# A change to a kernel

A Trainium2 kernel in Tile. Each change is traced through the code before it is run; then its result is given, and at the end why.

## The inputs

From the reference program:

~~~python
kernel_name = 'mk_gps_d1_gnn_r16_cd2c35'
~~~

The reference program's inputs, by name, type and shape:

~~~text
x: float32 [625, 1024]
src: int32 [20000]
dst: int32 [20000]
L0_gnn_W_self0: float32 [1024, 1024]
L0_gnn_W_neigh0: float32 [1024, 1024]
L0_gnn_b0: float32 [1024]
L0_gnn_W_self1: float32 [1024, 1024]
L0_gnn_W_neigh1: float32 [1024, 1024]
L0_gnn_b1: float32 [1024]
L0_mix_Wq: float32 [1024, 1024]
L0_mix_Wk: float32 [1024, 1024]
L0_mix_Wv: float32 [1024, 1024]
L0_mix_Wo: float32 [1024, 1024]
L0_mix_bo: float32 [1024]
L0_ffn_router_w: float32 [1024, 8]
L0_ffn_w1: float32 [8, 1024, 1024]
L0_ffn_w2: float32 [8, 1024, 1024]
L0_ffn_shared_gate_up: float32 [1024, 2048]
L0_ffn_shared_down: float32 [1024, 1024]
L0_ffn_shared_gate_w: float32 [1024, 1]
~~~

## The kernel

This version passes the check below.

~~~python
from contextlib import ExitStack
import concourse.bass as bass
import concourse.tile as tile
from concourse import mybir
from concourse.bass import ds
from concourse._compat import with_exitstack
from concourse.masks import make_identity
F32 = mybir.dt.float32
F32R = mybir.dt.float32r
F16 = mybir.dt.float16
BF16 = mybir.dt.bfloat16
I32 = mybir.dt.int32
U32 = mybir.dt.uint32
AF = mybir.ActivationFunctionType
ALU = mybir.AluOpType
AX = mybir.AxisListType
N = 625
T = 125
NT = N // T
NP = N + 1
D = 1024
KT = D // 128
E = 20000
SUB = 5
NSUB = E // (T * SUB)
GS = 6
HW = 313
NE = 8
CAP = 256
OVB = 6
ROWS = NE * CAP + OVB * 128
PARTS = ((0, 314), (314, 312))
EPS = 1e-5
MAGIC = 1.5 * 2.0 ** 23
@with_exitstack
def gps_layer(ctx: ExitStack, tc: tile.TileContext, x, src, dst,
              ws0, wn0, b0, ws1, wn1, b1, wq, wk, wv, wo, bo,
              router_w, w1, w2, sgu, sdown, sgw, out):
    nc = tc.nc
    const = ctx.enter_context(tc.tile_pool(name="const", bufs=1))
    big = ctx.enter_context(tc.tile_pool(name="big", bufs=6))
    wts = ctx.enter_context(tc.tile_pool(name="wts", bufs=3))
    tmp = ctx.enter_context(tc.tile_pool(name="tmp", bufs=3))
    small = ctx.enter_context(tc.tile_pool(name="small", bufs=4))
    psum = ctx.enter_context(tc.tile_pool(name="psum", bufs=8, space=bass.MemoryType.PSUM))
    dram = ctx.enter_context(tc.tile_pool(name="dram", bufs=1, space=bass.MemoryType.DRAM))
    def slot_t(name, dt=F32R):
        t = big.tile([128, KT, NP], dt, name=name, tag="big")
        return t
    def slot_n(name, dt=F32):
        t = big.tile([128, NT, D], dt, name=name, tag="big")
        return t
    def bank(name="ps"):
        return psum.tile([128, 512], F32, name=name, tag="ps")
    def split(srcap, hi, lo, eng=None):
        nc.scalar.copy(hi, srcap)
        (eng or nc.vector).tensor_sub(lo, srcap, hi.bitcast(F32))
    class Stream:
        def __init__(self, ahead, pool=wts, tag="wraw", pair=None):
            self.pool, self.tag, self.pair, self.ready = pool, tag, pair, []
            self.todo, self.loaded, self.ahead, self.raw = [], 0, ahead, {}
            self.used = 0
            self.stop = None
        def add(self, ap):
            self.todo.append(ap)
        def load(self, upto):
            while self.loaded < min(upto, len(self.todo), self.stop or upto):
                ap = self.todo[self.loaded]
                r = self.pool.tile([128, D], F32, name="wraw", tag=self.tag)
                v = r.rearrange("p (a b) -> p a b", b=ap.shape[2])
                nc.sync.dma_start(v, ap)
                self.raw[self.loaded] = r
                self.loaded += 1
        def next(self, eng=None):
            if self.ready:
                return self.ready.pop(0)
            i = self.used
            self.used += 1
            self.load(max(i + self.ahead, i + 1))
            ap = self.todo[i]
            r = self.raw.pop(i)
            if self.pair is not None:
                hi, lo = self.pair[:, i % 2, 0, :], self.pair[:, i % 2, 1, :]
            else:
                hi = wts.tile([128, D], F32R, name="whi", tag="whi")
                lo = wts.tile([128, D], F32R, name="wlo", tag="wlo")
            split(r, hi, lo, eng)
            b = ap.shape[2]
            return (hi.rearrange("p (a b) -> p a b", b=b), lo.rearrange("p (a b) -> p a b", b=b))
    st = Stream(3)
    def cols_ap(w, o):
        return w.rearrange("(k p) n -> p k n", p=128)[:, :, o * 128:(o + 1) * 128]
    def rows_ap(w, half, u):
        return w.rearrange("(k p) n -> p k n", p=128)[:, 2 * u:2 * u + 2, half * 512:(half + 1) * 512]
    def pair_aps(w):
        v = w.rearrange("(k p) n -> p k n", p=128)
        return [v[:, 4 * g:4 * g + 4, q * 256:(q + 1) * 256] for q in range(4) for g in range(2)]
    def add_ws(w, base=0):
        for o in range(KT):
            st.add(cols_ap(w, base + o))
    def add_ts(w):
        for half in range(2):
            for u in range(4):
                st.add(rows_ap(w, half, u))
    add_ws(wk)
    add_ts(wq)
    add_ts(wv)
    add_ts(wo)
    add_ts(wn0)
    add_ws(ws0)
    add_ts(wn1)
    add_ts(ws1)
    for o in range(KT):
        st.add(cols_ap(sgu, o))
        st.add(cols_ap(sgu, KT + o))
    for e in range(NE):
        for a in pair_aps(w1[e]):
            st.add(a)
        add_ts(w2[e])
    st.stop = len(st.todo)
    add_ts(sdown)
    def ts_half(xh, xl, accs, first=True, last=True, step=None):
        for u in range(4):
            wh, wl = st.next()
            for t in range(NT):
                c = slice(t * T, (t + 1) * T)
                for k in range(2):
                    kt = 2 * u + k
                    f = first and kt == 0
                    s = last and kt == KT - 1
                    nc.tensor.matmul(accs[t][:T, :], xh[:, kt, c], wh[:, k, :], start=f, stop=False)
                    nc.tensor.matmul(accs[t][:T, :], xh[:, kt, c], wl[:, k, :], start=False, stop=False)
                    nc.tensor.matmul(accs[t][:T, :], xl[:, kt, c], wh[:, k, :], start=False, stop=s)
            if step:
                step(u)
    def ws_tile(xh, xl, accs, parts, last=True, w=None, step=None):
        wh, wl = w or st.next()
        for kt in range(KT):
            for (c0, n), ps in zip(parts, accs):
                c = slice(c0, c0 + n)
                s = last and kt == KT - 1
                nc.tensor.matmul(ps[:, :n], wh[:, kt, :], xh[:, kt, c], start=kt == 0, stop=False)
                nc.tensor.matmul(ps[:, :n], wh[:, kt, :], xl[:, kt, c], start=False, stop=False)
                nc.tensor.matmul(ps[:, :n], wl[:, kt, :], xh[:, kt, c], start=False, stop=s)
            if step:
                step()
    ident = const.tile([128, 128], F32, name="ident")
    make_identity(nc, ident)
    iota = const.tile([128, N], F16, name="iota")
    nc.gpsimd.iota(iota, pattern=[[1, N]], base=0, channel_multiplier=0,
                   allow_small_or_imprecise_dtypes=True)
    ones = const.tile([128, 128], F32, name="ones")
    nc.vector.memset(ones, 1.0)
    eps = const.tile([128, 1], F32, name="eps")
    nc.vector.memset(eps, EPS)
    mid = const.tile([128, 1], F32, name="mid")
    nc.vector.memset(mid, -2000.0 / 4096.0)
    edges = big.tile([128, 4, SUB * T], F32, name="edges", tag="big")
    ei = big.tile([128, 2, SUB * T], I32, name="ei", tag="big")
    nc.sync.dma_start(ei[:NSUB, 0, :], src.rearrange("(p c) -> p c", p=NSUB))
    nc.sync.dma_start(ei[:NSUB, 1, :], dst.rearrange("(p c) -> p c", p=NSUB))
    nc.vector.tensor_copy(edges[:NSUB, 0:2, :], ei[:NSUB])
    edt = const.tile([128, 2 * SUB, NSUB], F32, name="edt")
    sval = const.tile([128, SUB, NSUB], F32, name="sval")
    pse = bank("psed").rearrange("p (a b) -> p a b", b=NSUB)
    for i in range(2 * SUB):
        nc.tensor.transpose(pse[:T, i, :], edges[:NSUB, i // SUB, (i % SUB) * T:(i % SUB + 1) * T],
                            ident[:NSUB, :NSUB])
    nc.vector.tensor_copy(edt[:T], pse[:T, :2 * SUB, :])
    esrc, edst = edt[:T, :SUB, :], edt[:T, SUB:, :]
    nc.vector.tensor_scalar(sval[:T], esrc, float(HW), None, op0=ALU.is_ge)
    nc.vector.scalar_tensor_tensor(esrc, sval[:T], -float(HW), esrc, op0=ALU.mult, op1=ALU.add)
    nc.vector.tensor_scalar(sval[:T], sval[:T], 4095.0, 1.0, op0=ALU.mult, op1=ALU.add)
    ext = const.tile([32, 8], F32, name="ext")
    nc.vector.reduce_max(ext[:NSUB, 0:1], edges[:NSUB, 1, :], axis=AX.X)
    nc.vector.tensor_reduce(ext[:NSUB, 1:2], edges[:NSUB, 1, :], axis=AX.X, op=ALU.min)
    nc.vector.tensor_scalar(ext[:NSUB, 2:4], ext[:NSUB, 0:2], float(T), None, op0=ALU.is_ge)
    for j in range(2, NT):
        nc.vector.scalar_tensor_tensor(ext[:NSUB, 2:4], ext[:NSUB, 0:2], float(j * T), ext[:NSUB, 2:4],
                                       op0=ALU.is_ge, op1=ALU.add)
    nc.vector.tensor_tensor(ext[:NSUB, 4:5], ext[:NSUB, 2:3], ext[:NSUB, 3:4], op=ALU.not_equal)
    nc.vector.scalar_tensor_tensor(ext[:NSUB, 5:6], ext[:NSUB, 4:5], float(NT), ext[:NSUB, 2:3],
                                   op0=ALU.mult, op1=ALU.max)
    psl = bank("pssel")
    nc.tensor.transpose(psl[:1, :NSUB], ext[:NSUB, 5:6], ident[:NSUB, :NSUB])
    sel = const.tile([1, NSUB], I32, name="sel")
    nc.vector.tensor_copy(sel, psl[:1, :NSUB])
    zeros = const.tile([128, 128], F16, name="zeros")
    nc.vector.memset(zeros, 0.0)
    def layernorm(xt, yt):
        stt = small.tile([128, 2, 6], F32, name="bnst")
        for h in range(2):
            nc.vector.bn_stats(stt[:T, h, :], xt[:, h * 512:(h + 1) * 512])
        mv = small.tile([128, 2], F32, name="mv")
        nc.vector.bn_aggr(mv[:T], stt[:T])
        a = small.tile([128, 1], F32, name="lna")
        nc.vector.tensor_scalar(a[:T], mv[:T, 1:2], EPS, None, op0=ALU.add)
        y = small.tile([128, 1], F32, name="lny")
        nc.scalar.activation(y[:T], a[:T], AF.Sqrt)
        nc.vector.reciprocal(y[:T], y[:T])
        z = small.tile([128, 1], F32, name="lnz")
        nc.vector.scalar_tensor_tensor(z[:T], y[:T], y[:T, 0:1], a[:T], op0=ALU.mult, op1=ALU.mult)
        nc.vector.tensor_scalar(z[:T], z[:T], -0.5, 1.5, op0=ALU.mult, op1=ALU.add)
        nc.vector.tensor_mul(y[:T], y[:T], z[:T])
        nc.vector.tensor_scalar(yt, xt, mv[:T, 0:1], y[:T, 0:1], op0=ALU.subtract, op1=ALU.mult)
    def to_t(nat, t, hi, lo):
        for g in range(2):
            ps = bank("pst").rearrange("p (a b) -> p a b", b=128)
            for k in range(4):
                kt = 4 * g + k
                nc.tensor.transpose(ps[:, k, :T], nat[:, kt * 128:(kt + 1) * 128], ident[:T, :T])
            split(ps[:, :, :T], hi[:, 4 * g:4 * g + 4, t * T:(t + 1) * T],
                  lo[:, 4 * g:4 * g + 4, t * T:(t + 1) * T])
    def pad(*tiles):
        for t in tiles:
            nc.vector.memset(t[:, :, N:NP].bitcast(F32), 0.0)
    def recip(dsttile, a, scratch):
        nc.vector.reciprocal(dsttile, a)
        nc.vector.scalar_tensor_tensor(scratch, dsttile, -1.0, a, op0=ALU.mult, op1=ALU.mult)
        nc.vector.tensor_scalar(scratch, scratch, 2.0, None, op0=ALU.add)
        nc.vector.tensor_mul(dsttile, dsttile, scratch)
    at_ctx = ExitStack()
    atp = at_ctx.enter_context(tc.tile_pool(name="atp", bufs=1))
    ath = atp.tile([128, NT, NP], F32R, name="ath")
    atl = atp.tile([128, NT, NP], F32R, name="atl")
    araw = slot_n("araw")
    hotb = big.tile([128, 2 * SUB, N + HW], F16, name="hotb", tag="big")
    pa, counted = [], [None]
    def one_hots(u):
        for i in range(SUB):
            ohd, ohs = hotb[:T, u % 2 * SUB + i, :N], hotb[:T, u % 2 * SUB + i, N:]
            nc.vector.tensor_scalar(ohd, iota[:T], edst[:, i, u:u + 1], None, op0=ALU.is_equal)
            nc.vector.tensor_scalar(ohs, iota[:T, :HW], esrc[:, i, u:u + 1], sval[:T, i, u:u + 1],
                                    op0=ALU.is_equal, op1=ALU.mult)
    def count(u):
        if u % GS == 0:
            pa[:] = [bank("pa") for _ in range(NT)]
            for j in range(NT):
                nc.tensor.matmul(pa[j][:T, :HW], zeros[:T, :T], iota[:T, :HW], start=True, stop=False)
        v = nc.tensor.value_load(sel[0:1, u:u + 1], min_val=0, max_val=NT)
        for arm in tc.Switch({mybir.EngineType.PE: v}, NT + 1):
            for i in range(SUB):
                h = hotb[:T, u % 2 * SUB + i, :]
                for j in range(NT) if arm == NT else (arm,):
                    nc.tensor.matmul(pa[j][:T, :HW], h[:, j * T:(j + 1) * T], h[:, N:], start=False, stop=False)
        if u % GS == GS - 1 or u == NSUB - 1:
            for j in range(NT):
                nc.tensor.matmul(pa[j][:T, :HW], zeros[:T, :T], iota[:T, :HW], start=False, stop=True)
            for j in range(NT):
                ct = tmp.tile([128, 2, HW], F32, name="ct", tag="tmp")
                c1, c0 = ct[:T, 0, :], ct[:T, 1, :]
                nc.scalar.activation(c1, pa[j][:T, :HW], AF.Identity, bias=mid[:T], scale=2.0 ** -12)
                nc.vector.tensor_scalar(c1, c1, MAGIC, MAGIC, op0=ALU.add, op1=ALU.subtract)
                a0, a1 = araw[:T, j, :HW], araw[:T, j, HW:NP]
                if u < GS:
                    nc.vector.scalar_tensor_tensor(a0, c1, -4096.0, pa[j][:T, :HW], op0=ALU.mult, op1=ALU.add)
                    nc.gpsimd.tensor_copy(a1, c1)
                else:
                    nc.vector.scalar_tensor_tensor(c0, c1, -4096.0, pa[j][:T, :HW], op0=ALU.mult, op1=ALU.add)
                    nc.gpsimd.tensor_add(a0, a0, c0)
                    counted[0] = nc.gpsimd.tensor_add(a1, a1, c1)
    xnh, xnl = slot_t("xnh"), slot_t("xnl")
    pad(xnh, xnl)
    xts = big.tile([128, NT, D], F32, name="xts", tag="big")
    for t in range(NT):
        nc.sync.dma_start(xts[:T, t, :], x[t * T:(t + 1) * T, :])
    for t in range(NT):
        xt = xts[:, t, :]
        layernorm(xt[:T], xt[:T])
        to_t(xt[:T], t, xnh, xnl)
        if t == 0:
            one_hots(0)
    knat = slot_n("knat")
    ksum = const.tile([128, KT], F32, name="ksum")
    krs = const.tile([128, KT], F32, name="krs")
    kscr = const.tile([128, KT], F32, name="kscr")
    kqb = big.tile([128, 8, 640], F32, name="kqb", tag="big")
    def keys_back(o):
        ke = kqb[:, o % 3, :N]
        for t0, n in ((0, 3), (3, 2)):
            ps = bank("pskt").rearrange("p (a b) -> p a b", b=128)
            for t in range(n):
                nc.tensor.transpose(ps[:T, t, :], ke[:, (t0 + t) * T:(t0 + t + 1) * T], ident)
            nc.scalar.copy(knat[:T, t0:t0 + n, o * 128:(o + 1) * 128], ps[:T, :n, :])
    def keys_exp(o):
        ke = kqb[:, o % 3, :N]
        mx = small.tile([128, 2], F32, name="mx")
        nc.vector.reduce_max(mx[:, 0:1], ke, axis=AX.X)
        nc.vector.tensor_scalar(mx[:, 1:2], mx[:, 0:1], -1.0, None, op0=ALU.mult)
        nc.scalar.activation(ke, ke, AF.Exp, bias=mx[:, 1:2], accum_out=ksum[:, o:o + 1])
    wk_now, kps = [None, None], [None]
    def keys_step(s):
        o, i, h = s // 4, s // 2 % 2, s % 2
        if i == 0 and h == 0:
            wk_now[0] = wk_now[1] or st.next()
        if i == 1 and h == 0 and o < KT - 1:
            wk_now[1] = st.next(nc.gpsimd)
        if h == 0:
            kps[0] = bank("psk")
        wh, wl = wk_now[0]
        c0, n = PARTS[i]
        c, ps = slice(c0, c0 + n), kps[0]
        for kt in range(4 * h, 4 * h + 4):
            nc.tensor.matmul(ps[:, :n], wh[:, kt, :], xnh[:, kt, c], start=kt == 0, stop=False)
            nc.tensor.matmul(ps[:, :n], wh[:, kt, :], xnl[:, kt, c], start=False, stop=False)
            nc.tensor.matmul(ps[:, :n], wl[:, kt, :], xnh[:, kt, c], start=False, stop=kt == KT - 1)
        if h == 1:
            n = min(n, N - c0)
            nc.scalar.copy(kqb[:, o % 3, c0:c0 + n], ps[:, :n])
    for u in range(NSUB):
        if u + 1 < NSUB:
            one_hots(u + 1)
        if u >= 2 and (u - 2) % 4 == 3:
            keys_exp((u - 2) // 4)
        if u >= 4 and (u - 4) % 4 == 3:
            keys_back((u - 4) // 4)
        keys_step(u)
        count(u)
    keys_exp(KT - 1)
    def mean_counts():
        for j in range(NT):
            dg = small.tile([128, 4], F32, name="dg")
            nc.vector.reduce_sum(dg[:T, 0:1], araw[:T, j, :N], axis=AX.X)
            nc.vector.tensor_scalar(dg[:T, 1:2], dg[:T, 0:1], 1.0, None, op0=ALU.max)
            recip(dg[:T, 2:3], dg[:T, 1:2], dg[:T, 3:4])
            nc.vector.tensor_scalar(araw[:T, j, :N], araw[:T, j, :N], dg[:T, 2:3], None, op0=ALU.mult)
    def adjacency():
        for j in range(NT):
            for s0, n in ((0, 3), (3, 2)):
                ps = bank("psat").rearrange("p (a b) -> p a b", b=128)
                for s in range(n):
                    nc.tensor.transpose(ps[:T, s, :T], araw[:T, j, (s0 + s) * T:(s0 + s + 1) * T], ident[:T, :T])
                c = slice(j * T, (j + 1) * T)
                split(ps[:T, :n, :T], ath[:T, s0:s0 + n, c], atl[:T, s0:s0 + n, c])
        for a in (ath, atl):
            nc.vector.memset(a[:T, :, N:NP].bitcast(F32), 0.0)
    xsd = dram.tile([ROWS, D], F32, name="xsd")
    ysd = dram.tile([ROWS, D], F32, name="ysd")
    zt = const.tile([128, 256], F32, name="zt")
    nc.gpsimd.memset(zt, 0.0)
    zrows = [(xsd, r) for r in range(0, ROWS, 256)] + [(ysd, r) for r in range(NE * CAP, ROWS, 256)]
    with tc.issue_after(counted[0].ins):
        for buf, r in zrows:
            nc.gpsimd.dma_start(buf[r:r + 256, :].rearrange("(p a) (c d) -> p (a c) d", p=128, d=256),
                                zt[:, None, :].to_broadcast([128, 8, 256]))
    qt = slot_t("qt", F32)
    def queries_back(half, t, q):
        qf = q.rearrange("p h d -> p (h d)")
        pt = bank("psqt").rearrange("p (a b) -> p a b", b=128)
        for k in range(4):
            nc.tensor.transpose(pt[:, k, :T], qf[:T, k * 128:(k + 1) * 128], ident[:T, :T])
        nc.scalar.copy(qt[:, 4 * half:4 * half + 4, t * T:(t + 1) * T], pt[:, :, :T])
    def queries(half, accs):
        for t in range(NT):
            ps = accs[t][:T, :].rearrange("p (h d) -> p h d", d=64)
            q = kqb[:, 3 + t, :512].rearrange("p (h d) -> p h d", d=64)
            qm = small.tile([128, 3, 8], F32, name="qm")
            nc.vector.reduce_max(qm[:T, 0, :], ps, axis=AX.X)
            nc.vector.tensor_tensor(q[:T], ps, qm[:T, 0, :, None].to_broadcast([T, 8, 64]), op=ALU.subtract)
            nc.scalar.activation(q[:T], q[:T], AF.Exp)
            nc.vector.reduce_sum(qm[:T, 0, :], q[:T], axis=AX.X)
            recip(qm[:T, 1, :], qm[:T, 0, :], qm[:T, 2, :])
            nc.vector.tensor_tensor(q[:T], q[:T], qm[:T, 1, :, None].to_broadcast([T, 8, 64]), op=ALU.mult)
            yield half, t, q
    accs = [bank("psq") for _ in range(NT)]
    ts_half(xnh, xnl, accs, step=lambda u: keys_back(KT - 1) if u == 1 else None)
    back = iter(list(queries(0, accs)))
    accs = [bank("psq") for _ in range(NT)]
    ts_half(xnh, xnl, accs, step=lambda u: [queries_back(*a) for a in (next(back, None), next(back, None)) if a])
    back = iter(list(queries(1, accs)))
    mean_counts()
    vnat = slot_n("vnat")
    for half in range(2):
        accs = [bank("psv") for _ in range(NT)]
        ts_half(xnh, xnl, accs,
                step=lambda u: [queries_back(*a) for a in (next(back, None), next(back, None)) if a])
        if half == 0:
            adjacency()
        for t in range(NT):
            (nc.scalar.copy if t % 2 else nc.vector.tensor_copy)(
                vnat[:T, t, half * 512:(half + 1) * 512], accs[t][:T, :])
    recip(krs, ksum, kscr)
    nc.vector.tensor_scalar(krs, krs, 0.125, None, op0=ALU.mult)
    cbd = const.tile([128, KT, 128], F32, name="cbd", tag="shared")
    nc.gpsimd.memset(cbd, 0.0)
    for o in range(KT):
        ps = bank("psc")
        for t in range(NT):
            c = slice(o * 128, (o + 1) * 128)
            nc.tensor.matmul(ps[:, :128], knat[:T, t, c], vnat[:T, t, c], start=t == 0, stop=t == NT - 1)
        for h in range(2):
            r = slice(h * 64, (h + 1) * 64)
            nc.vector.tensor_scalar(cbd[r, o, r], ps[r, r], krs[r, o:o + 1], None, op0=ALU.mult)
    aoh, aol = slot_t("aoh"), slot_t("aol")
    for o in range(KT):
        for c0, n in PARTS:
            n = min(n, N - c0)
            ps = bank("psa")
            nc.tensor.matmul(ps[:, :n], cbd[:, o, :], qt[:, o, c0:c0 + n], start=True, stop=True)
            split(ps[:, :n], aoh[:, o, c0:c0 + n], aol[:, o, c0:c0 + n])
    bsum = const.tile([128, D], F32, name="bsum", tag="shared")
    btmp = tmp.tile([128, D], F32, name="btmp", tag="tmp")
    nc.gpsimd.dma_start(bsum[:T], b1[None, :].to_broadcast([T, D]))
    nc.gpsimd.dma_start(btmp[:T], bo[None, :].to_broadcast([T, D]))
    nc.gpsimd.tensor_add(bsum[:T], bsum[:T], btmp[:T])
    accd = dram.tile([N, D], F32, name="accd")
    for half in range(2):
        hs = slice(half * 512, (half + 1) * 512)
        accs = [bank("pso") for _ in range(NT)]
        ts_half(aoh, aol, accs)
        for t in range(NT):
            xr = tmp.tile([128, 512], F32, name="xr", tag="tmp")
            nc.gpsimd.dma_start(xr[:T], x[t * T:(t + 1) * T, hs])
            nc.gpsimd.tensor_add(xr[:T], xr[:T], bsum[:T, hs])
            nc.vector.tensor_add(xr[:T], accs[t][:T, :], xr[:T])
            nc.gpsimd.dma_start(accd[t * T:(t + 1) * T, hs], xr[:T])
    b0n = const.tile([KT, 128], F32, name="b0n")
    nc.gpsimd.dma_start(b0n, b0.rearrange("(k p) -> k p", p=128))
    b0t = const.tile([128, KT], F32, name="b0t")
    psb = bank("psb")
    nc.tensor.transpose(psb[:, :KT], b0n, ident[:KT, :KT])
    nc.vector.tensor_copy(b0t, psb[:, :KT])
    def neighbours(xh, xl, gh, gl):
        for half in range(2):
            hs = slice(half * 512, (half + 1) * 512)
            accs = [bank("psg") for _ in range(NT)]
            ts_half(xh, xl, accs)
            for t in range(NT):
                split(accs[t][:T, :], gh[:T, t, hs], gl[:T, t, hs])
    g0h, g0l = slot_n("g0h", F32R), slot_n("g0l", F32R)
    neighbours(xnh, xnl, g0h, g0l)
    hth, htl = slot_t("hth"), slot_t("htl")
    pad(hth, htl)
    for o in range(KT):
        accs = [bank("psh") for _ in PARTS]
        ws_tile(xnh, xnl, accs, PARTS, last=False)
        fo = slice(o * 128, (o + 1) * 128)
        for (c0, n), ps in zip(PARTS, accs):
            c = slice(c0, c0 + n)
            for s in range(NT):
                nc.tensor.matmul(ps[:, :n], g0h[:T, s, fo], ath[:T, s, c], start=False, stop=False)
                nc.tensor.matmul(ps[:, :n], g0h[:T, s, fo], atl[:T, s, c], start=False, stop=False)
                nc.tensor.matmul(ps[:, :n], g0l[:T, s, fo], ath[:T, s, c], start=False, stop=s == NT - 1)
            n = min(n, N - c0)
            c = slice(c0, c0 + n)
            hr = tmp.tile([128, 314], F32, name="hr", tag="tmp")
            nc.scalar.activation(hr[:, :n], ps[:, :n], AF.Relu, bias=b0t[:, o:o + 1])
            split(hr[:, :n], hth[:, o, c], htl[:, o, c])
    g1h, g1l = slot_n("g1h", F32R), slot_n("g1l", F32R)
    neighbours(hth, htl, g1h, g1l)
    x2 = slot_n("x2")
    for half in range(2):
        hs = slice(half * 512, (half + 1) * 512)
        accs = [bank("psx") for _ in range(NT)]
        ts_half(hth, htl, accs, last=False)
        for t in range(NT):
            c = slice(t * T, (t + 1) * T)
            ps = accs[t][:T, :]
            for s in range(NT):
                nc.tensor.matmul(ps, ath[:T, s, c], g1h[:T, s, hs], start=False, stop=False)
                nc.tensor.matmul(ps, atl[:T, s, c], g1h[:T, s, hs], start=False, stop=False)
                nc.tensor.matmul(ps, ath[:T, s, c], g1l[:T, s, hs], start=False, stop=s == NT - 1)
            nc.gpsimd.dma_start(x2[:T, t, hs], accd[c, hs])
            nc.vector.tensor_add(x2[:T, t, hs], ps, x2[:T, t, hs])
    at_ctx.close()
    xfh, xfl = slot_t("xfh"), slot_t("xfl")
    pad(xfh, xfl)
    late = ctx.enter_context(tc.tile_pool(name="late", bufs=1))
    rwf = late.tile([128, KT, 10], F32, name="rwf")
    nc.gpsimd.memset(rwf, 0.0)
    nc.gpsimd.dma_start(rwf[:, :, 0:NE], router_w.rearrange("(k p) e -> p k e", p=128))
    nc.gpsimd.dma_start(rwf[:, :, NE:NE + 1], sgw.rearrange("(k p) e -> p k e", p=128))
    rwh = late.tile([128, KT, 10], F32R, name="rwh")
    rwl = late.tile([128, KT, 10], F32R, name="rwl")
    split(rwf, rwh, rwl)
    xfn = slot_n("xfn")
    sth = stl = None
    lgt = late.tile([16, NP], F32, name="lgt")
    def logits():
        for c0, n in PARTS:
            ps = bank("psr")
            c = slice(c0, c0 + n)
            for kt in range(KT):
                nc.tensor.matmul(ps[:10, :n], rwh[:, kt, :], xfh[:, kt, c], start=kt == 0, stop=False)
                nc.tensor.matmul(ps[:10, :n], rwh[:, kt, :], xfl[:, kt, c], start=False, stop=False)
                nc.tensor.matmul(ps[:10, :n], rwl[:, kt, :], xfh[:, kt, c], start=False, stop=kt == KT - 1)
            nc.vector.tensor_copy(lgt[:10, c], ps[:10, :n])
    SPARTS = ((0, 3 * T - 1), (3 * T - 1, NP - 3 * T + 1))
    def shared_mul(o, g, u):
        for i, (c0, n) in enumerate(SPARTS):
            n = min(n, N - c0)
            sx = tmp.tile([128, 3 * T], F32, name="sgt", tag="tmp")
            nc.scalar.activation(sx[:, :n], g[i][:, :n], AF.Silu)
            nc.vector.tensor_mul(sx[:, :n], sx[:, :n], u[i][:, :n])
            split(sx[:, :n], sth[:, o, c0:c0 + n], stl[:, o, c0:c0 + n])
    for t in range(NT):
        layernorm(x2[:T, t, :], xfn[:T, t, :])
        to_t(xfn[:T, t, :], t, xfh, xfl)
        if t == 2:
            wg, wu = st.next(), st.next()
            ga, up = [bank("psga")], [bank("psup")]
            ws_tile(xfh, xfl, ga, SPARTS[:1], w=wg)
            ws_tile(xfh, xfl, up, SPARTS[:1], w=wu)
    ga.append(bank("psga"))
    up.append(bank("psup"))
    ws_tile(xfh, xfl, ga[1:], SPARTS[1:], w=wg)
    ws_tile(xfh, xfl, up[1:], SPARTS[1:], w=wu)
    logits()
    sth, stl = slot_t("sth"), slot_t("stl")
    shared_mul(0, ga, up)
    it8 = late.tile([128, NE], F32, name="it8")
    nc.gpsimd.iota(it8, pattern=[[1, NE]], base=0, channel_multiplier=0,
                   allow_small_or_imprecise_dtypes=True)
    e256 = late.tile([128, NE], F32, name="e256")
    nc.vector.tensor_scalar(e256, it8, float(CAP), None, op0=ALU.mult)
    onesb = late.tile([128, 128], BF16, name="onesb")
    nc.vector.memset(onesb, 1.0)
    before = late.tile([128, 128], BF16, name="before")
    jp = late.tile([128, 128], F32, name="jp")
    nc.gpsimd.iota(jp, pattern=[[1, 128]], base=0, channel_multiplier=-1,
                   allow_small_or_imprecise_dtypes=True)
    nc.vector.tensor_scalar(before, jp, 0.0, None, op0=ALU.is_gt)
    def rt(name, *shape, dt=F32):
        return late.tile([128, *shape], dt, name=name)
    bc = lambda ap, n: ap[:, :, None].to_broadcast([T, NT, n])
    b8 = lambda ap: ap[:, None, :].to_broadcast([T, NT, NE])
    for o in range(1, KT):
        if o == 2:
            lg = rt("lg", NT, 10)
            pst = bank("pslt").rearrange("p (t e) -> p t e", e=32)
            for t in range(NT):
                nc.tensor.transpose(pst[:T, t, :10], lgt[:10, t * T:(t + 1) * T], ident[:10, :10])
            nc.vector.tensor_copy(lg[:T], pst[:T, :NT, :10])
            pm, pq, pscr = rt("pm", NT), rt("pq", NT), rt("pscr", NT)
            prob = rt("prob", NT, NE)
            nc.vector.reduce_max(pm[:T], lg[:T, :, :NE], axis=AX.X)
            nc.vector.tensor_tensor(prob[:T], lg[:T, :, :NE], bc(pm[:T], NE), op=ALU.subtract)
            nc.scalar.activation(prob[:T], prob[:T], AF.Exp)
            nc.vector.reduce_sum(pm[:T], prob[:T], axis=AX.X)
            recip(pq[:T], pm[:T], pscr[:T])
            nc.vector.tensor_tensor(prob[:T], prob[:T], bc(pq[:T], NE), op=ALU.mult)
            sg = rt("sg", NT)
            nc.scalar.activation(sg[:T], lg[:T, :, NE], AF.Sigmoid)
            top = rt("top", NT, 8)
            topi = rt("topi", NT, 8, dt=U32)
            for t in range(NT):
                nc.vector.max(top[:T, t, :], prob[:T, t, :])
                nc.vector.max_index(topi[:T, t, :], top[:T, t, :], prob[:T, t, :])
            tif = rt("tif", NT, 2)
            nc.vector.tensor_copy(tif[:T], topi[:T, :, 0:2])
            oh = [rt(f"oh{k}", NT, NE) for k in range(2)]
            for k in range(2):
                nc.vector.tensor_tensor(oh[k][:T], b8(it8[:T]), bc(tif[:T, :, k], NE), op=ALU.is_equal)
            hot = rt("hot", NT, NE, dt=BF16)
            nc.vector.tensor_add(hot[:T], oh[0][:T], oh[1][:T])
        if o == 3:
            psn = bank("psn").rearrange("p (t e) -> p t e", e=NE)
            for t in range(NT + 1):
                for s in range(min(t, NT)):
                    nc.tensor.matmul(psn[:, t, :] if t == NT else psn[:T, t, :],
                                     onesb[:T, :] if t == NT else onesb[:T, :T], hot[:T, s, :],
                                     start=s == 0, stop=t == NT and s == NT - 1)
                if t < NT:
                    nc.tensor.matmul(psn[:T, t, :], before[:T, :T], hot[:T, t, :], start=t == 0, stop=True)
            rk = rt("rk", NT + 1, NE)
            nc.vector.tensor_copy(rk[:T], psn[:T, :NT + 1, :])
            cnt = rk[:T, NT, :]
            ovn, ovt = rt("ovn", NE), rt("ovt", NE)
            nc.vector.tensor_scalar(ovn[:T], cnt, float(CAP), None, op0=ALU.is_gt)
            for m in range(1, 3):
                nc.vector.scalar_tensor_tensor(ovn[:T], cnt, float(CAP + 128 * m), ovn[:T], op0=ALU.is_gt, op1=ALU.add)
            ovb = rt("ovb", NE + 1)
            nc.vector.memset(ovb, 0.0)
            for e in range(NE):
                nc.vector.tensor_add(ovb[:T, e + 1:e + 2], ovb[:T, e:e + 1], ovn[:T, e:e + 1])
            nc.vector.tensor_scalar(ovt[:T], ovb[:T, :NE], 128.0, float(NE * CAP - CAP), op0=ALU.mult, op1=ALU.add)
            nc.vector.tensor_sub(ovt[:T], ovt[:T], e256[:T])
            sm, sl = rt("sm", NT, NE), rt("sl", NT, NE)
            nc.vector.tensor_scalar(sm[:T], rk[:T, :NT, :], float(CAP), None, op0=ALU.is_ge)
            nc.vector.tensor_tensor(sm[:T], sm[:T], b8(ovt[:T]), op=ALU.mult)
            nc.vector.tensor_add(sm[:T], sm[:T], rk[:T, :NT, :])
            nc.vector.tensor_tensor(sm[:T], sm[:T], b8(e256[:T]), op=ALU.add)
            slot = [rt(f"slot{k}", NT, dt=I32) for k in range(2)]
            slf = rt("slf", NT)
            for k in range(2):
                nc.vector.tensor_mul(sl[:T], sm[:T], oh[k][:T])
                nc.vector.reduce_sum(slf[:T], sl[:T], axis=AX.X)
                nc.vector.tensor_copy(slot[k][:T], slf[:T])
            oe, oi = rt("oe", OVB), rt("oi", OVB + 1, dt=I32)
            for j in range(OVB):
                nc.vector.tensor_scalar(ovn[:1], ovb[:1, 1:], float(j), None, op0=ALU.is_le)
                nc.vector.reduce_sum(oe[:1, j:j + 1], ovn[:1], axis=AX.X)
            nc.vector.tensor_scalar(oi[:1, :OVB], oe[:1], float(NE - 1), None, op0=ALU.min)
            nc.vector.tensor_copy(oi[:1, OVB:], ovb[:1, NE:])
            for t in range(NT):
                for k in range(2):
                    nc.gpsimd.indirect_dma_start(
                        out=xsd[:, :], out_offset=bass.IndirectOffsetOnAxis(ap=slot[k][:T, t:t + 1], axis=0),
                        in_=xfn[:T, t, :], in_offset=None)
        ga = [bank("psga") for _ in SPARTS]
        ws_tile(xfh, xfl, ga, SPARTS)
        up = [bank("psup") for _ in SPARTS]
        ws_tile(xfh, xfl, up, SPARTS)
        shared_mul(o, ga, up)
    def expert_load(row, blocks):
        xb = late.tile([128, 2, D], F32, name="xb")
        for b in range(blocks):
            nc.gpsimd.dma_start(xb[:, b, :], xsd[ds(row + b * 128, 128), :])
        return xb
    def expert_in(xb, blocks):
        xs = big.tile([128, 2, KT, 128 * blocks], F32R, name="xs", tag="big")
        for b in range(blocks):
            for g in range(2):
                ps = bank("psxt").rearrange("p (a b) -> p a b", b=128)
                for k in range(4):
                    nc.tensor.transpose(ps[:, k, :], xb[:, b, (4 * g + k) * 128:(4 * g + k + 1) * 128], ident)
                split(ps, xs[:, 0, 4 * g:4 * g + 4, b * 128:(b + 1) * 128],
                      xs[:, 1, 4 * g:4 * g + 4, b * 128:(b + 1) * 128])
        return xs
    def expert(row, blocks, xs, nxt, between=None):
        w = 128 * blocks
        he = big.tile([128, 2, KT, w], F32R, name="he", tag="big")
        for q in range(KT // 2):
            ps = [bank("pse") for _ in range(2)]
            for g in range(2):
                wh, wl = nxt()
                for a in range(2):
                    for k in range(4):
                        kt = 4 * g + k
                        c = slice(a * 128, (a + 1) * 128)
                        nc.tensor.matmul(ps[a][:, :w], wh[:, k, c], xs[:, 0, kt, :], start=kt == 0, stop=False)
                        nc.tensor.matmul(ps[a][:, :w], wh[:, k, c], xs[:, 1, kt, :], start=False, stop=False)
                        nc.tensor.matmul(ps[a][:, :w], wl[:, k, c], xs[:, 0, kt, :], start=False, stop=kt == KT - 1)
            s = tmp.tile([128, 2, w], F32, name="set", tag="tmp")
            for a in range(2):
                nc.scalar.activation(s[:, a, :], ps[a][:, :w], AF.Silu)
            split(s, he[:, 0, 2 * q:2 * q + 2, :], he[:, 1, 2 * q:2 * q + 2, :])
        r = between() if between else None
        for half in range(2):
            hs = slice(half * 512, (half + 1) * 512)
            accs = [bank("psy") for _ in range(blocks)]
            for u in range(4):
                wh, wl = nxt()
                for b in range(blocks):
                    c = slice(b * 128, (b + 1) * 128)
                    for k in range(2):
                        kt = 2 * u + k
                        nc.tensor.matmul(accs[b], he[:, 0, kt, c], wh[:, k, :], start=kt == 0, stop=False)
                        nc.tensor.matmul(accs[b], he[:, 0, kt, c], wl[:, k, :], start=False, stop=False)
                        nc.tensor.matmul(accs[b], he[:, 1, kt, c], wh[:, k, :], start=False, stop=kt == KT - 1)
            for b in range(blocks):
                y = tmp.tile([128, 512], F32, name="y", tag="tmp")
                nc.vector.tensor_copy(y, accs[b])
                nc.gpsimd.dma_start(ysd[ds(row + b * 128, 128), hs], y)
        return r
    xs = expert_in(expert_load(0, 2), 2)
    for e in range(NE):
        last = e == NE - 1
        xb = None if last else expert_load((e + 1) * CAP, 2)
        xs = expert(e * CAP, 2, xs, st.next, None if last else lambda: expert_in(xb, 2))
    st.stop = None
    st.load(st.used + 3)
    st.ready = [st.next(), st.next()]
    n_over = nc.values_load(oi[0:1, OVB:OVB + 1], min_val=0, max_val=OVB)
    with tc.For_i(0, n_over, 1) as j:
        ej = nc.values_load(oi[0:1, ds(j, 1)], min_val=0, max_val=NE - 1)
        row = NE * CAP + j * 128
        ovw = big.tile([128, 2, 2, D], F32R, name="ovw", tag="big")
        ov = Stream(1, tag="tmp", pool=tmp, pair=ovw)
        for a in pair_aps(w1[ds(ej, 1)].rearrange("e k n -> (e k) n")):
            ov.add(a)
        for half in range(2):
            for u in range(4):
                ov.add(rows_ap(w2[ds(ej, 1)].rearrange("e k n -> (e k) n"), half, u))
        expert(row, 1, expert_in(expert_load(row, 1), 1), ov.next)
    ys = [slot_n(f"ys{k}") for k in range(2)]
    for t in range(NT):
        for k in range(2):
            nc.gpsimd.indirect_dma_start(
                out=ys[k][:T, t, :], out_offset=None, in_=ysd[:, :],
                in_offset=bass.IndirectOffsetOnAxis(ap=slot[k][:T, t:t + 1], axis=0))
    for half in range(2):
        hs = slice(half * 512, (half + 1) * 512)
        accs = [bank("psz") for _ in range(NT)]
        ts_half(sth, stl, accs)
        for t in range(NT):
            o = x2[:T, t, hs]
            for k in range(2):
                nc.vector.scalar_tensor_tensor(o, ys[k][:T, t, hs], top[:T, t, k:k + 1], o, op0=ALU.mult, op1=ALU.add)
            nc.vector.scalar_tensor_tensor(o, accs[t][:T, :], sg[:T, t:t + 1], o, op0=ALU.mult, op1=ALU.add)
            nc.sync.dma_start(out[t * T:(t + 1) * T, hs], o)
_INS = ['x', 'src', 'dst', 'L0_gnn_W_self0', 'L0_gnn_W_neigh0', 'L0_gnn_b0', 'L0_gnn_W_self1',
        'L0_gnn_W_neigh1', 'L0_gnn_b1', 'L0_mix_Wq', 'L0_mix_Wk', 'L0_mix_Wv', 'L0_mix_Wo', 'L0_mix_bo',
        'L0_ffn_router_w', 'L0_ffn_w1', 'L0_ffn_w2', 'L0_ffn_shared_gate_up', 'L0_ffn_shared_down',
        'L0_ffn_shared_gate_w']
_OUTS = [((N, D), 'float32')]
def kernel(**inputs):
    import numpy as _np
    import concourse.bacc as _bacc
    import concourse.tile as _tile
    from concourse import mybir as _mybir
    from concourse.bass_utils import run_bass_kernel_spmd as _run
    nc = _bacc.Bacc("TRN2", target_bir_lowering=False, num_devices=1)
    arrays, args = {}, []
    for name in _INS:
        a = _np.ascontiguousarray(inputs[name])
        arrays[f"in_{name}_dram"] = a
        args.append(nc.dram_tensor(f"in_{name}_dram", a.shape, _mybir.dt.from_np(a.dtype), kind="ExternalInput").ap())
    for i, (shape, dtype) in enumerate(_OUTS):
        dt = _mybir.dt.from_np(_np.dtype(dtype))
        args.append(nc.dram_tensor(f"out_{i}_dram", shape, dt, kind="ExternalOutput").ap())
    with _tile.TileContext(nc) as tc:
        gps_layer(tc, *args)
    r = _run(nc, [arrays], core_ids=[0])
    got = tuple(r.results[0][f"out_{i}_dram"] for i in range(len(_OUTS)))
    return got[0]
~~~

## The check

Each version is built for the chip and then run in the instruction-level simulator with its race detector on. The run must end, and the outputs must be finite and agree with the reference within bounds. A version can fail by a data race, a semaphore race, a deadlock, NaN or inf, wrong values, a read of memory that it has not written, or a refusal by the build. The simulator fills memory that was never written with NaN and refuses most reads of bytes that still belong to an earlier tile. Tile gives a tile its slot at its first write; tiles of one tag take their slots in the order in which the code first writes them, while other ready work may be reordered; a deadlock over slots is found when the kernel is built.

## Change 1, to the kernel above

~~~diff
--- before.py
+++ after.py
@@ -24,6 +24,7 @@
 SUB = 5
 NSUB = E // (T * SUB)
 GS = 6
+NG = -(-NSUB // GS)
 HW = 313
 NE = 8
 CAP = 256
@@ -149,12 +150,55 @@
     iota = const.tile([128, N], F16, name="iota")
     nc.gpsimd.iota(iota, pattern=[[1, N]], base=0, channel_multiplier=0,
                    allow_small_or_imprecise_dtypes=True)
-    ones = const.tile([128, 128], F32, name="ones")
-    nc.vector.memset(ones, 1.0)
-    eps = const.tile([128, 1], F32, name="eps")
-    nc.vector.memset(eps, EPS)
     mid = const.tile([128, 1], F32, name="mid")
-    nc.vector.memset(mid, -2000.0 / 4096.0)
+    nc.gpsimd.memset(mid, MAGIC)
+    umid = const.tile([128, 1], F32, name="umid")
+    nc.gpsimd.memset(umid, -MAGIC)
+    def layernorm(xt, yt, eng=None):
+        stt = small.tile([128, 2, 6], F32, name="bnst")
+        for h in range(2):
+            nc.vector.bn_stats(stt[:T, h, :], xt[:, h * 512:(h + 1) * 512])
+        mv = small.tile([128, 2], F32, name="mv")
+        nc.vector.bn_aggr(mv[:T], stt[:T])
+        a = small.tile([128, 1], F32, name="lna")
+        nc.vector.tensor_scalar(a[:T], mv[:T, 1:2], EPS, None, op0=ALU.add)
+        y = small.tile([128, 1], F32, name="lny")
+        nc.scalar.activation(y[:T], a[:T], AF.Sqrt)
+        nc.vector.reciprocal(y[:T], y[:T])
+        z = small.tile([128, 1], F32, name="lnz")
+        nc.vector.scalar_tensor_tensor(z[:T], y[:T], y[:T, 0:1], a[:T], op0=ALU.mult, op1=ALU.mult)
+        nc.vector.tensor_scalar(z[:T], z[:T], -0.5, 1.5, op0=ALU.mult, op1=ALU.add)
+        nc.vector.tensor_mul(y[:T], y[:T], z[:T])
+        if eng is None:
+            nc.vector.tensor_scalar(yt, xt, mv[:T, 0:1], y[:T, 0:1], op0=ALU.subtract, op1=ALU.mult)
+        else:
+            nc.vector.scalar_tensor_tensor(z[:T], mv[:T, 0:1], -1.0, y[:T], op0=ALU.mult, op1=ALU.mult)
+            nc.scalar.activation(yt, xt, AF.Identity, bias=z[:T], scale=y[:T])
+    def to_t(nat, t, hi, lo):
+        for g in range(2):
+            ps = bank("pst").rearrange("p (a b) -> p a b", b=128)
+            for k in range(4):
+                kt = 4 * g + k
+                nc.tensor.transpose(ps[:, k, :T], nat[:, kt * 128:(kt + 1) * 128], ident[:T, :T])
+            split(ps[:, :, :T], hi[:, 4 * g:4 * g + 4, t * T:(t + 1) * T],
+                  lo[:, 4 * g:4 * g + 4, t * T:(t + 1) * T])
+    def pad(*tiles):
+        for t in tiles:
+            nc.vector.memset(t[:, :, N:NP].bitcast(F32), 0.0)
+    def recip(dsttile, a, scratch):
+        nc.vector.reciprocal(dsttile, a)
+        nc.vector.scalar_tensor_tensor(scratch, dsttile, -1.0, a, op0=ALU.mult, op1=ALU.mult)
+        nc.vector.tensor_scalar(scratch, scratch, 2.0, None, op0=ALU.add)
+        nc.vector.tensor_mul(dsttile, dsttile, scratch)
+    xnh, xnl = slot_t("xnh"), slot_t("xnl")
+    pad(xnh, xnl)
+    xts = big.tile([128, NT, D], F32, name="xts", tag="big")
+    for t in range(NT):
+        nc.sync.dma_start(xts[:T, t, :], x[t * T:(t + 1) * T, :])
+    def first_norm(t):
+        layernorm(xts[:T, t, :], xts[:T, t, :], nc.scalar)
+        to_t(xts[:T, t, :], t, xnh, xnl)
+    first_norm(0)
     edges = big.tile([128, 4, SUB * T], F32, name="edges", tag="big")
     ei = big.tile([128, 2, SUB * T], I32, name="ei", tag="big")
     nc.sync.dma_start(ei[:NSUB, 0, :], src.rearrange("(p c) -> p c", p=NSUB))
@@ -171,6 +215,10 @@
     nc.vector.tensor_scalar(sval[:T], esrc, float(HW), None, op0=ALU.is_ge)
     nc.vector.scalar_tensor_tensor(esrc, sval[:T], -float(HW), esrc, op0=ALU.mult, op1=ALU.add)
     nc.vector.tensor_scalar(sval[:T], sval[:T], 4095.0, 1.0, op0=ALU.mult, op1=ALU.add)
+    nsrc = const.tile([128, SUB, NSUB], F32, name="nsrc")
+    nval = const.tile([128, SUB, NSUB], F32, name="nval")
+    nc.gpsimd.tensor_scalar(nsrc[:T], esrc, -1.0, None, op0=ALU.mult)
+    nc.gpsimd.tensor_scalar(nval[:T], sval[:T], -1.0, None, op0=ALU.mult)
     ext = const.tile([32, 8], F32, name="ext")
     nc.vector.reduce_max(ext[:NSUB, 0:1], edges[:NSUB, 1, :], axis=AX.X)
     nc.vector.tensor_reduce(ext[:NSUB, 1:2], edges[:NSUB, 1, :], axis=AX.X, op=ALU.min)
@@ -186,39 +234,11 @@
     sel = const.tile([1, NSUB], I32, name="sel")
     nc.vector.tensor_copy(sel, psl[:1, :NSUB])
     zeros = const.tile([128, 128], F16, name="zeros")
-    nc.vector.memset(zeros, 0.0)
-    def layernorm(xt, yt):
-        stt = small.tile([128, 2, 6], F32, name="bnst")
-        for h in range(2):
-            nc.vector.bn_stats(stt[:T, h, :], xt[:, h * 512:(h + 1) * 512])
-        mv = small.tile([128, 2], F32, name="mv")
-        nc.vector.bn_aggr(mv[:T], stt[:T])
-        a = small.tile([128, 1], F32, name="lna")
-        nc.vector.tensor_scalar(a[:T], mv[:T, 1:2], EPS, None, op0=ALU.add)
-        y = small.tile([128, 1], F32, name="lny")
-        nc.scalar.activation(y[:T], a[:T], AF.Sqrt)
-        nc.vector.reciprocal(y[:T], y[:T])
-        z = small.tile([128, 1], F32, name="lnz")
-        nc.vector.scalar_tensor_tensor(z[:T], y[:T], y[:T, 0:1], a[:T], op0=ALU.mult, op1=ALU.mult)
-        nc.vector.tensor_scalar(z[:T], z[:T], -0.5, 1.5, op0=ALU.mult, op1=ALU.add)
-        nc.vector.tensor_mul(y[:T], y[:T], z[:T])
-        nc.vector.tensor_scalar(yt, xt, mv[:T, 0:1], y[:T, 0:1], op0=ALU.subtract, op1=ALU.mult)
-    def to_t(nat, t, hi, lo):
-        for g in range(2):
-            ps = bank("pst").rearrange("p (a b) -> p a b", b=128)
-            for k in range(4):
-                kt = 4 * g + k
-                nc.tensor.transpose(ps[:, k, :T], nat[:, kt * 128:(kt + 1) * 128], ident[:T, :T])
-            split(ps[:, :, :T], hi[:, 4 * g:4 * g + 4, t * T:(t + 1) * T],
-                  lo[:, 4 * g:4 * g + 4, t * T:(t + 1) * T])
-    def pad(*tiles):
-        for t in tiles:
-            nc.vector.memset(t[:, :, N:NP].bitcast(F32), 0.0)
-    def recip(dsttile, a, scratch):
-        nc.vector.reciprocal(dsttile, a)
-        nc.vector.scalar_tensor_tensor(scratch, dsttile, -1.0, a, op0=ALU.mult, op1=ALU.mult)
-        nc.vector.tensor_scalar(scratch, scratch, 2.0, None, op0=ALU.add)
-        nc.vector.tensor_mul(dsttile, dsttile, scratch)
+    start = const.tile([128, HW], F16, name="start")
+    nc.gpsimd.memset(zeros, 0.0)
+    nc.gpsimd.memset(start, -16.0)
+    onesh = const.tile([128, 128], F16, name="onesh")
+    nc.gpsimd.memset(onesh, 1.0)
     at_ctx = ExitStack()
     atp = at_ctx.enter_context(tc.tile_pool(name="atp", bufs=1))
     ath = atp.tile([128, NT, NP], F32R, name="ath")
@@ -230,13 +250,18 @@
         for i in range(SUB):
             ohd, ohs = hotb[:T, u % 2 * SUB + i, :N], hotb[:T, u % 2 * SUB + i, N:]
             nc.vector.tensor_scalar(ohd, iota[:T], edst[:, i, u:u + 1], None, op0=ALU.is_equal)
-            nc.vector.tensor_scalar(ohs, iota[:T, :HW], esrc[:, i, u:u + 1], sval[:T, i, u:u + 1],
-                                    op0=ALU.is_equal, op1=ALU.mult)
+            v = sval[:T, i, u:u + 1]
+            if i == 2 or (i == 4 and u % 2):
+                ab = small.tile([128, HW], F16, name="ab", bufs=2)
+                nc.scalar.activation(ab[:T], iota[:T, :HW], AF.Abs, bias=nsrc[:T, i, u:u + 1])
+                nc.scalar.activation(ohs, ab[:T], AF.Relu, bias=v, scale=nval[:T, i, u:u + 1])
+            else:
+                nc.vector.tensor_scalar(ohs, iota[:T, :HW], esrc[:, i, u:u + 1], v, op0=ALU.is_equal, op1=ALU.mult)
     def count(u):
         if u % GS == 0:
             pa[:] = [bank("pa") for _ in range(NT)]
             for j in range(NT):
-                nc.tensor.matmul(pa[j][:T, :HW], zeros[:T, :T], iota[:T, :HW], start=True, stop=False)
+                nc.tensor.matmul(pa[j][:T, :HW], onesh[:T, :T], start[:T], start=True, stop=False)
         v = nc.tensor.value_load(sel[0:1, u:u + 1], min_val=0, max_val=NT)
         for arm in tc.Switch({mybir.EngineType.PE: v}, NT + 1):
             for i in range(SUB):
@@ -250,25 +275,19 @@
                 ct = tmp.tile([128, 2, HW], F32, name="ct", tag="tmp")
                 c1, c0 = ct[:T, 0, :], ct[:T, 1, :]
                 nc.scalar.activation(c1, pa[j][:T, :HW], AF.Identity, bias=mid[:T], scale=2.0 ** -12)
-                nc.vector.tensor_scalar(c1, c1, MAGIC, MAGIC, op0=ALU.add, op1=ALU.subtract)
+                nc.scalar.activation(c1, c1, AF.Identity, bias=umid[:T])
                 a0, a1 = araw[:T, j, :HW], araw[:T, j, HW:NP]
                 if u < GS:
                     nc.vector.scalar_tensor_tensor(a0, c1, -4096.0, pa[j][:T, :HW], op0=ALU.mult, op1=ALU.add)
                     nc.gpsimd.tensor_copy(a1, c1)
+                    nc.gpsimd.tensor_scalar(a0, a0, 16.0 * T * NG, None, op0=ALU.add)
                 else:
                     nc.vector.scalar_tensor_tensor(c0, c1, -4096.0, pa[j][:T, :HW], op0=ALU.mult, op1=ALU.add)
                     nc.gpsimd.tensor_add(a0, a0, c0)
                     counted[0] = nc.gpsimd.tensor_add(a1, a1, c1)
-    xnh, xnl = slot_t("xnh"), slot_t("xnl")
-    pad(xnh, xnl)
-    xts = big.tile([128, NT, D], F32, name="xts", tag="big")
-    for t in range(NT):
-        nc.sync.dma_start(xts[:T, t, :], x[t * T:(t + 1) * T, :])
-    for t in range(NT):
-        xt = xts[:, t, :]
-        layernorm(xt[:T], xt[:T])
-        to_t(xt[:T], t, xnh, xnl)
-        if t == 0:
+    for t in range(1, NT):
+        first_norm(t)
+        if t == 2:
             one_hots(0)
     knat = slot_n("knat")
     ksum = const.tile([128, KT], F32, name="ksum")
@@ -288,16 +307,18 @@
         nc.vector.reduce_max(mx[:, 0:1], ke, axis=AX.X)
         nc.vector.tensor_scalar(mx[:, 1:2], mx[:, 0:1], -1.0, None, op0=ALU.mult)
         nc.scalar.activation(ke, ke, AF.Exp, bias=mx[:, 1:2], accum_out=ksum[:, o:o + 1])
-    wk_now, kps = [None, None], [None]
+    wks, kps = {}, [None]
     def keys_step(s):
         o, i, h = s // 4, s // 2 % 2, s % 2
-        if i == 0 and h == 0:
-            wk_now[0] = wk_now[1] or st.next()
-        if i == 1 and h == 0 and o < KT - 1:
-            wk_now[1] = st.next(nc.gpsimd)
+        if 2 <= s < 6:
+            o, i = (1, 0) if s < 4 else (0, 1)
+        if s == 0:
+            wks[0], wks[1] = st.next(), st.next(nc.gpsimd)
+        if i == 1 and h == 0 and 0 < o < KT - 1:
+            wks[o + 1] = st.next(nc.gpsimd)
         if h == 0:
             kps[0] = bank("psk")
-        wh, wl = wk_now[0]
+        wh, wl = wks[o]
         c0, n = PARTS[i]
         c, ps = slice(c0, c0 + n), kps[0]
         for kt in range(4 * h, 4 * h + 4):
@@ -339,10 +360,12 @@
     zt = const.tile([128, 256], F32, name="zt")
     nc.gpsimd.memset(zt, 0.0)
     zrows = [(xsd, r) for r in range(0, ROWS, 256)] + [(ysd, r) for r in range(NE * CAP, ROWS, 256)]
-    with tc.issue_after(counted[0].ins):
-        for buf, r in zrows:
-            nc.gpsimd.dma_start(buf[r:r + 256, :].rearrange("(p a) (c d) -> p (a c) d", p=128, d=256),
-                                zt[:, None, :].to_broadcast([128, 8, 256]))
+    def fill(n):
+        for _ in range(n):
+            if zrows:
+                buf, r = zrows.pop(0)
+                nc.gpsimd.dma_start(buf[r:r + 256, :].rearrange("(p a) (c d) -> p (a c) d", p=128, d=256),
+                                    zt[:, None, :].to_broadcast([128, 8, 256]))
     qt = slot_t("qt", F32)
     def queries_back(half, t, q):
         qf = q.rearrange("p h d -> p (h d)")
@@ -412,6 +435,7 @@
             xr = tmp.tile([128, 512], F32, name="xr", tag="tmp")
             nc.gpsimd.dma_start(xr[:T], x[t * T:(t + 1) * T, hs])
             nc.gpsimd.tensor_add(xr[:T], xr[:T], bsum[:T, hs])
+            fill(1)
             nc.vector.tensor_add(xr[:T], accs[t][:T, :], xr[:T])
             nc.gpsimd.dma_start(accd[t * T:(t + 1) * T, hs], xr[:T])
     b0n = const.tile([KT, 128], F32, name="b0n")
@@ -425,6 +449,7 @@
             hs = slice(half * 512, (half + 1) * 512)
             accs = [bank("psg") for _ in range(NT)]
             ts_half(xh, xl, accs)
+            fill(2)
             for t in range(NT):
                 split(accs[t][:T, :], gh[:T, t, hs], gl[:T, t, hs])
     g0h, g0l = slot_n("g0h", F32R), slot_n("g0l", F32R)
~~~

### Trace

1. The hunks in order.
 - Constants: `NG = -(-NSUB // GS)`.
 - Setup: `ones` and `eps` go, `mid` becomes MAGIC, and `umid` = -MAGIC is new. The helpers move up, and `layernorm` gains a ScalarE ending.
 - `xnh`, `xnl`, `xts` (tag `big`) and `first_norm(0)` now come ahead of `edges` and `ei`.
 - New `nsrc`, `nval` [128, 5, 32] on GpSimd.
 - New `start` and `onesh` in F16; `zeros` is now filled by GpSimd.
 - `one_hots`: some source rows are made by Abs and Relu through `ab`.
 - `count`: the seed matmul, the rounding and the offset of `a0` change.
 - Layernorm loop: t runs 1..4, with `one_hots(0)` at t == 2.
 - `keys_step`: steps 2..5 are permuted, and weights are held in the dict `wks`.
 - Zero fills of `xsd`/`ysd` go through `fill(n)`, called in the Wo loop and in `neighbours`.

2. Constants. NSUB = 20000 / 625 = 32 and GS = 6. Groups close at u = 5, 11, 17, 23, 29 and 31, six in all, and NG = 6. The two agree.

3. Removed names. Is `ones` or `eps` read later? The later code reads `onesb`, and `layernorm` uses the Python value EPS. Neither tile has a reader left.

4. Count arithmetic. The seed is `matmul(pa[j][:T, :HW], onesh[:T, :T], start[:T], start=True, stop=False)`, which gives 125 * 1 * -16 = -2000 in every element. The group then holds low + 4096*hi - 2000, with low at most 6*625 = 3750. The first activation forms hi + (low - 2000)/4096 + MAGIC. The fraction lies in [-0.489, 0.428], so the sum rounds to MAGIC + hi. The Trainium skill (ScalarE) states scale and bias as one fused multiply-add with a single rounding, and scaling by 2^-12 is exact anyway. The second activation subtracts MAGIC. `a0` becomes low - 2000 per group, so six groups leave -12000, and `16.0 * T * NG` = 12000 is added once, under `u < GS`. This is exact. `a1` has no offset to remove.

5. New operands. `nc.gpsimd.tensor_scalar(a0, a0, ...)` touches SBUF only, as do `nsrc` and `nval`. The read of `pa[j]` stays on VectorE and ScalarE. `nsrc` is written after the line that subtracts HW from `esrc`, and `nval` after the final `sval`. Both are complete before the first `one_hots`.

6. Abs and Relu. `ab` = |iota - e| is an integer up to 312, exact in F16. Relu(v - v*ab) gives v at ab = 0 and 0 elsewhere, for v = 1 or 4096. That is the same one-hot row. `ab` has its own tag of 1,252 bytes before padding, which is small.

7. Layernorm on ScalarE. z = -mean * y, then Identity(y*x + z) in place. The final reads of `z` as a Newton term precede its rewrite in program order, and Tile orders the accesses. The result equals the old form up to rounding.

8. Slots of tag `big`. First writes run `xnh`, `xnl`, `xts`, `ei`, `edges`, `hotb`: six tiles in six slots. The seventh is `kqb`, first written in `keys_step(1)`. Does it wait on something behind itself? `ei` ends at the copy into `edges`, and `edges` ends at the transposes and the `ext` reductions, both ahead of it. `araw` (u = 5) and `knat` (u = 7) then take slots of finished tiles, with `xts` ending after t = 4. No cycle appears.

9. `keys_step` by hand.
 - s = 0, 1: o = 0, i = 0. At s = 0 `wks[0]` and `wks[1]` are fetched. At s = 1 `kqb[:, 0, 0:314]` is written.
 - s = 2, 3: remapped to (1, 0). At s = 3 `kqb[:, 1, 0:314]` is written.
 - s = 4, 5: remapped to (0, 1). At s = 5 `kqb[:, 0, 314:625]` is written, because `if h == 1` gates the copy.
 - s = 6, 7: (1, 1). `wks[2]` is fetched at s = 6, and `kqb[:, 1, 314:625]` is written at s = 7.
 - s = 16: o = 4, i = 0, reading `wks[4]`, fetched at s = 14.
 - s = 31: o = 7, i = 1, with `wks[7]` fetched at s = 26.
 At most three `whi` tiles live at once (0, 1 and the next), which fits bufs = 3.

10. Who reads key block 0, and when? The u loop is not in the diff: `if u >= 2 and (u - 2) % 4 == 3: keys_exp((u - 2) // 4)` stands before `keys_step(u)`. At u = 5, (5 - 2) % 4 = 3, so `keys_exp(0)` is traced before `keys_step(5)`. It runs `nc.vector.reduce_max(mx[:, 0:1], ke, axis=AX.X)` with `ke = kqb[:, 0, :N]`, all 625 columns.
 In the old order the second part was stored at s = 3, two trips earlier. Now it is stored at s = 5, later in the same trip. Columns 314..624 of block 0 have no writer under the name `kqb` at that read. `kqb[:, 0, 0:314]` does have one, from s = 1.

11. Could the scheduler still put the store first? Dependencies follow the order in which accesses are traced. The later store overlaps the earlier read and the in-place Exp, so it is ordered behind them. The fault stands on every schedule.

12. What do those bytes hold? They are bytes 1256..2499 of the slot. `kqb` takes a slot used before, by `ei`, `edges` or `xts`. With `ei` or `edges`, partitions 0..31 hold that tile's bytes and the rest were never written. With `xts`, partitions 0..124 hold normalized x. In each case the read covers another tile's data, unwritten memory, or both. If a run went on, NaN would reach `ksum`, and block 0's second half would be stored raw after the Exp.

13. Do the other blocks share this? `keys_exp(1)` is at u = 9 and its parts are stored at s = 3 and s = 7. `keys_exp(2)` is at u = 13, with stores at s = 9 and s = 11. Those close, so only block 0 is affected.

14. Zero fills. `zrows` has 11 + 3 = 14 entries. The Wo loop issues 2*5 = 10, and the first `neighbours` issues 2*2 = 4, so the list is empty well before the scatter into `xsd`. Tile tracks the DRAM tiles, so this closes.

15. Weighing. The counting rewrite, the one-hots, the slots and the fills hold. The one fault is certain: `keys_exp(0)` at u = 5 reads half of its block before `keys_step(5)` writes it. The first symptom expected is a refused read of unwritten or stale bytes, with NaN as the lesser alternative.

Verdict before the run: it reads memory that it has not written, or goes out of bounds (chance of passing: 3 in 100).

### Result

The version read memory that it had not written, or went out of bounds.

~~~text
RuntimeError: Attempt to read data for sbuf tensor kqb_314 (id: 58) accessed memory that's potentially conflicting with
  - ei_127 (line 203, id: 19)
~~~

## Trying a fix

Step 10 found it. The refused read is of `kqb_314`; `ei_127`, with its line 203 and id 19, is the slot's earlier tile, the first candidate of step 12. The repair must trace `keys_exp(0)` after `keys_step(5)` and before `keys_back(0)` at u = 7, so at u = 6.

~~~diff
--- before.py
+++ after.py
@@ -332,6 +332,6 @@
         if u + 1 < NSUB:
             one_hots(u + 1)
-        if u >= 2 and (u - 2) % 4 == 3:
-            keys_exp((u - 2) // 4)
+        if u >= 3 and (u - 3) % 4 == 3:
+            keys_exp((u - 3) // 4)
         if u >= 4 and (u - 4) % 4 == 3:
             keys_back((u - 4) // 4)
~~~

The Exp of block o now stands at u = 4o + 6, after its last store (s = 5 for block 0) and before `keys_back(o)` at 4o + 7. Block 6 lands at u = 30, and block 7 keeps its call after the loop. Block o + 3 reuses the buffer from s = 4o + 13, so nothing is overwritten early. No tile is added. The remaining risk is a fault in the counting or the fills that the refused read hid. Chance of passing: 90 in 100.

The patched version passed the check.

The run confirms that with `keys_exp(0)` at u = 6 the check passes; the patched version was not run on a chip. The patch cures the fault and keeps the remap, but leaves one trip instead of two between each in-loop Exp and its `keys_back`. "must trace ... so at u = 6" is too strong: `keys_exp` stands above `keys_back`, so u = 7 would serve, as would a call after `keys_step(5)` in trip 5.

## Why change 1 failed

Tile orders conflicting accesses as traced, so a later store cannot feed an earlier read of the same bytes. Before the change, `keys_step(3)` stored the second part of block 0, two trips ahead of `keys_exp(0)` at u = 5.

A chip would be harmed too, by the code (not run): `ksum` sums the exponentials of leftover bytes, and the store traced later leaves columns 314 to 624 of block 0 as raw keys for `knat`.

The trace in hindsight. The forecast of the trace was right, and for the real cause. Steps 10 and 11 decided it and hold. One bound is loose: step 9 says "At most three `whi` tiles live at once (0, 1 and the next)". In code order `wks[0]` is last read at s = 5 and `wks[2]` is fetched at s = 6, so two are live. Step 12 left the former owner open among `ei`, `edges` and `xts`; the message settles it. Step 13 is borne out by the code; the patched version does not test it, because it moves every Exp call in the loop. The pass also shows no second fault behind the refused read, in line with step 15. Step 10 used loop lines outside the change's diff, but they are printed in the kernel.

To carry over. When a change permutes the steps that fill a buffer in parts, recompute the trip of the last store to each part and compare it with the trip of every reader of that part, and where the trips are equal compare their order within the trip. Include readers in an unchanged loop and any call that a later schedule pushes past the loop's end.
